# A change to a kernel

A Trainium2 kernel in raw Bass. Each change is traced through the code before it is run; then its result is given, and at the end why.

## The inputs

From the reference program:

~~~python
kernel_name = 'mk_cond_resid_d2_seqx_r8_66e575'
~~~

The reference program's inputs, by name, type and shape:

~~~text
x: float32 [8, 128, 512]
itok_B_0_15: int32 [8]
itok_Bx16_0_63: int32 [8, 16]
itok_B_207_1644: int32 [8]
L0_cond_weight: float32 [16, 512, 512]
L1_cond_Wq: float32 [4096, 512]
L1_cond_Wk: float32 [1024, 512]
L1_cond_Wv: float32 [1024, 512]
L1_cond_Wo: float32 [512, 4096]
L1_cond_q_norm_w: float32 [128]
L1_cond_k_norm_w: float32 [128]
L1_cond_k_cache: float32 [64, 32, 8, 128]
L1_cond_v_cache: float32 [64, 32, 8, 128]
~~~

## The kernel

This version passes the check below. Parts that the changes do not touch are left out, as marked.

~~~python
from contextlib import ExitStack
import numpy as np
import concourse.bass as bass
from concourse import mybir
F32 = mybir.dt.float32
F32R = mybir.dt.float32r
BF16 = mybir.dt.bfloat16
F16 = mybir.dt.float16
I32 = mybir.dt.int32
ALU = mybir.AluOpType
ACT = mybir.ActivationFunctionType
P = 128
NB = 8
NK = 8
G = 4
HID = 512
D = 128
NT = 4
NPG = 16
PSZ = 32
KEYS = 640
NU = NB * NK
# ... lines 23 to 38 left out
ROOT_D = float(np.sqrt(D))
T_BANK = (0, 1, 0, 0, 1)
NL = NB + 1
# ... lines 42 to 47 stand in the diff
NGRP = NPG // 4
HI_ACT = {(0, 6): (0, 1), (0, 7): (1, 0), (0, 8): (1, 1), (0, 9): (1, 1),
# ... lines 50 to 57 left out
    for hk in range(NK):
# ... lines 59 to 66 left out
def copies_of(period, act=False):
    if not 0 <= period < len(COPY_SP):
        return []
    first = sum(COPY_SP[:period]) + sum(COPY_ACT[:period]) + (COPY_SP[period] if act else 0)
    return [((k // NGRP + NL) % NB, k % NGRP)
            for k in range(first, first + (COPY_ACT if act else COPY_SP)[period])]
def build(nc, x, xt, lw, wall, kv, ids_lens, table, pages, qkw, consts, iota, out):
    with ExitStack() as ctx:
        def sb(name, shape, dt=F32):
            return ctx.enter_context(nc.sbuf_tensor(name, shape, dt))
        def pb(name, shape, dt=F32):
            return ctx.enter_context(nc.psum_tensor(name, shape, dt))
        def sem(name):
            return ctx.enter_context(nc.semaphore(name))
# ... lines 81 to 95 left out
        raw = sb("raw", [P, 4 * HID + 256])
        m1 = sb("m1", [P, G, D])
        m2 = sb("m2", [P, G, D])
        k1 = sb("k1", [P, D])
        k2 = sb("k2", [P, D])
        qh = sb("qh", [P, 2, G * P], F32R)
# ... lines 102 to 115 stand in the diff
        ssq = sb("ssq", [P, 2, 8])
# ... lines 117 to 143 left out
        lws = first[:, HID:5 * HID].rearrange("p (t n) -> p t n", t=4)
        upper = pr[:, G - G * (NA % 2):2 * G - G * (NA % 2), :].rearrange("p g k -> p (g k)")
        lws1 = upper[:, 0:2048].rearrange("p (t n) -> p t n", t=4)
        xts1 = upper[:, 2048:2560].rearrange("p (t n) -> p t n", t=4)
# ... lines 148 to 156 stand in the diff
            return a.bitcast(F16).rearrange("p (k n) -> p k n", n=P)
        ring_rest = pr[:, RING:2 * G, :].rearrange("p g k -> p (g k)")
# ... lines 159 to 164 stand in the diff
        T = pb("T", [P, 2, 512])
        O = pb("O", [P, 512])
# ... lines 167 to 172 stand in the diff
                                          slots("d_rawk", 2), slots("d_rawv", 2))
        d_lw = [slots("d_lwa", 4), slots("d_lwb", 1)]
        d_out = sem("d_out")
        d_copy = slots("d_copy", NB)
        d_k, d_v, d_mask, d_lenc, d_rows = (slots("d_k", 2), slots("d_v", 2), slots("d_mask", 2),
                                            sem("d_lenc"), sem("d_rows"))
        d_t1 = [slots("d_t1a", 2), slots("d_t1b", 2)]
        d_t2 = [slots("d_t2a", 2), slots("d_t2b", 2)]
        c_id0, c_ident, c_mhalf, c_mask_new = (sem("c_id0"), sem("c_ident"), sem("c_mhalf"),
                                               sem("c_mask_new"))
        c_ilf, c_tabf, c_kidx, c_kidx1, c_pos, c_ang, c_sin, c_cos = (
            sem("c_ilf"), sem("c_tabf"), sem("c_kidx"), sem("c_kidx1"), sem("c_pos"), sem("c_ang"), sem("c_sin"),
            sem("c_cos"))
        c_rope, c_ropep, c_ropew, c_lenc, c_rows = (sem("c_rope"), sem("c_ropep"), sem("c_ropew"),
                                                    sem("c_lenc"), sem("c_rows"))
        l_mm, l_add, l_t, l_hi, l_lo = (sem("l_mm"), sem("l_add"), sem("l_t"), sem("l_hi"),
                                        sem("l_lo"))
        w_hi, w_lo = slots("w_hi", NWC), slots("w_lo", NWC)
        p_q, p_kv, p_qt, p_kt, p_s, p_t, p_pv, p_y = (
            sem("p_q"), sem("p_kv"), sem("p_qt"), sem("p_kt"), sem("p_s"), sem("p_t"), sem("p_pv"),
            sem("p_y"))
# ... lines 194 to 207 stand in the diff
        kt_regs = [nc.sync.alloc_register(f"page{j}") for j in range(4)]
        id_reg = nc.sync.alloc_register("id")
        copy_regs = [nc.scalar.alloc_register(f"copied{j}") for j in range(12)]
        def bc(src, n):
            return src.unsqueeze(0).broadcast_to([P, n])
        def place(u):
            return (u - NA) % 2
        def slot(u, g):
            return G * place(u) + g if u < NA else (G * (u - NA) + g) % RING
        def lower16(u, g):
            part = slice(g % 2 * (KEYS // 2), (g % 2 + 1) * (KEYS // 2))
            return pr[:, slot(u, g - g % 2), part].bitcast(F16)
        def turned_at(u, t):
            if u == LAST:
# ... lines 222 to 236 stand in the diff
            if v >= 2 and t == 0:
                e.wait_ge(g_kc, v - 1)
# ... lines 239 to 248 left out
        def copy_page(e, b, k, number):
            rows = slice(2 if b >= NL - NB else 4, 2 * NK)
            e.dma_start(copy[rows, b, k, :].rearrange("r (s n) -> s r n", s=16),
                        kv[rows, bass.ds(number, 1), :].rearrange("r a (s n) -> (a s) r n", s=16)
                        ).then_inc(d_copy[b], 16)
        def load_k(e, v):
# ... lines 255 to 261 stand in the diff
        def l0_in(b):
# ... lines 263 to 291 left out
        def _(e):
# ... lines 293 to 326 left out
            def load_v(v):
# ... lines 328 to 335 stand in the diff
                if pair == 0:
                    if u == NA:
                        e.wait_ge(l_mm, NB)
# ... lines 339 to 345 stand in the diff
                    upper16[:, 2 * pair:2 * pair + 2, :].rearrange("p g k -> p (g k)")
                ).then_inc(d_t1[u % 2][pair], 16)
            def turn_lower(u, pair):
                if pair == 0:
# ... lines 350 to 356 stand in the diff
                    pr[:, slot(u, 2 * pair), :].bitcast(F16)
                ).then_inc(d_t2[u % 2][pair], 16)
# ... lines 359 to 387 left out
            for i in range(0, NA):
# ... lines 389 to 391 left out
                if i + 2 < NL:
                    for t in range(NT):
                        load_kt(e, kt_regs, i + 2, t)
                        if t == (1 if i else 0) and i + 3 < NB:
                            load_x(i + 3)
# ... lines 397 to 407 stand in the diff
                    turn_lower(i - 1, 1)
                if i + 1 < NU:
                    load_mask(i + 1)
                if i - 3 >= NU - NB:
                    store(i - 3)
                next_weights(i)
                if i == NA:
# ... lines 415 to 422 stand in the diff
            for half in range(2):
                e.wait_ge(v_y, NU + half)
# ... lines 425 to 428 left out
        def _(e):
            def gather_v(v, t):
                hk, b = divmod(v, NB)
                if t == 0:
# ... lines 433 to 443 stand in the diff
                ).then_inc(d_rawv[v % 2], 16)
            def minus(dst, src, hi):
                return e.tensor_tensor(dst, src, hi.bitcast(F32), ALU.subtract)
            def split_w(period, place):
                for hk, c in at_period(LO_POOL, period, place):
                    e.wait_ge(w_hi[c], hk + 1)
                    minus(wl[:, wl_cols(hk, c)], w_raw(hk, c), wh[:, wh_cols(hk, c)]
                          ).then_inc(w_lo[c], 1)
            def norm(u, g):
# ... lines 453 to 481 stand in the diff
                    e.wait_ge(p_s, 4 * (j - 1))
                minus(kl[:, j % 2, 0:512], rawk[raw_at(j)], kh[:, j % 2, 0:512]).then_inc(g_kc, 1)
            def q_sum(j):
                e.wait_ge(v_qm2, j + 1)
                e.tensor_tensor(m1[:, :, :], m1[:, :, :], m2[:, :, :], ALU.add).then_inc(q_added, 1)
# ... lines 487 to 503 left out
            def rope_part(n, part):
                src = sn if part < 2 else cs
                wt, scale = ((qw_s, -1.0), (kw_s, ROOT_D))[n]
                half = slice(64 * (part % 2), 64 * (part % 2) + 64)
                dst = tab[:, 2:NB, 2 * n + (part < 2), half]
                wv = wt[:, half].unsqueeze(1).broadcast_to([P, NB - 2, 64])
                e.wait_ge(c_sin if part < 2 else c_cos, 1)
                e.wait_ge(d_small, 16)
                e.tensor_tensor(dst, src[:, 2:NB, :], wv, ALU.mult).then_inc(c_ropew, 1)
                e.wait_ge(c_ropew, {0: 1, 2: 2, 3: 3}[part])
                e.tensor_scalar(dst, dst, -scale if part == 1 else scale, 1.0, ALU.mult,
                                ALU.mult).then_inc(c_ropep, 1)
            e.memset(ident[:, :], 0.0).then_inc(c_id0, 1)
            e.wait_ge(c_id0, 1)
# ... lines 518 to 523 stand in the diff
                gather_v(0, t)
            for t in range(2):
# ... lines 526 to 534 stand in the diff
                split_w(i, 0)
# ... lines 536 to 540 left out
                keys_lo(j)
# ... lines 542 to 550 stand in the diff
                if 0 <= i < NA:
                    for g in range(3):
                        norm(i, g)
                split_w(i, 1)
# ... lines 555 to 560 left out
            for i in range(NA + 1, NU + 1):
                j, w = i + 1, i - 1
                nxt = j < NU
                split_w(i, 0)
# ... lines 565 to 581 stand in the diff
                return e.activation(dst, src, ACT.Copy)
            def split_chunk(hk, c):
                e.wait_ge(d_w[c], 16 * (hk + 1))
                wait_products(e, NWC * hk + c - NWH)
                rounded(wh[:, wh_cols(hk, c)], w_raw(hk, c)).then_inc(w_hi[c], 1)
            def split_w(period, place):
                for hk, c in at_period(HI_ACT, period, place):
                    split_chunk(hk, c)
            def l0_hi(b):
                e.wait_ge(l_t, b + 1)
# ... lines 592 to 625 stand in the diff
                else:
                    e.wait_ge(d_k[j % 2], 16 * ((j - NL) // 2 + 1))
                if j >= 2:
                    e.wait_ge(p_s, 4 * (j - 1))
                rounded(kh[:, j % 2, 0:512], rawk[raw_at(j)]).then_inc(a_kc, 1)
            def q_squares(j):
                e.wait_ge(v_qm2, j + 1)
                for r in range(G):
                    part = Q[:, r * D:(r + 1) * D]
                    made = e.activation(part, part, ACT.Square, accum_out=ssq[:, j % 2, r:r + 1])
                made.then_inc(a_sqq, 1)
            def k_squares(j):
# ... lines 638 to 647 stand in the diff
                    first_page = NPG * b + 4 * t
# ... lines 649 to 652 left out
                return pages_of
# ... lines 654 to 663 stand in the diff
                             scale=rc[:, u % 2, g:g + 1]).then_inc(a_f1, 1)
            def norm_last(g):
                e.wait_ge(v_rc, 2 * LAST + 1)
                e.activation(pr[:, slot(LAST, g), :], pr[:, slot(LAST, g), :], ACT.Copy,
                             scale=rc[:, LAST % 2, g:g + 1]).then_inc(a_norm, 1)
            def q_hi(j):
                e.wait_ge(p_qt, j + 1)
                if j >= 2:
                    e.wait_ge(p_s, 4 * (j - 1))
                rounded(qh[:, j % 2, :], T[:, 1, :]).then_inc(a_q, 1)
# ... lines 674 to 676 left out
            def exp(u, g):
                e.wait_ge(v_max, 4 * u + g + 1)
                e.activation(pr[:, slot(u, g), :], pr[:, slot(u, g), :], ACT.Exp,
                             bias=nb[:, u % 2, g:g + 1], scale=-1.0,
                             accum_out=sm[:, u % 2, g:g + 1]).then_inc(a_exp, 1)
# ... lines 682 to 706 left out
            for i in range(-1, NA + 1):
                j, w, o, lb = i + 1, i - 1, i - 2, i + 2
                real, turn = i >= 0, w >= 0
# ... lines 710 to 720 left out
                if turn:
                    p_hi(w, 0)
# ... lines 723 to 733 stand in the diff
                    copy_page(e, *place)
# ... lines 735 to 757 left out
                if real:
                    exp(i, 3)
                for place in copied[3 * len(copied) // 4:4 * len(copied) // 4]:
# ... lines 761 to 767 stand in the diff
                    upper_plane(w, 2)
                    upper_plane(w, 3)
                if real:
                    exp(i, 0)
                if nxt:
                    q_squares(j)
                if o == LAST:
                    last_output_hi(0)
# ... lines 776 to 784 stand in the diff
                if nxt:
                    q_hi(j)
                if i + 2 < NU:
                    load_k(e, i + 2)
                if i < LAST:
# ... lines 790 to 825 stand in the diff
                      ).then_inc(w_lo[c], 1)
            def split_w(period, place):
                for hk, c in at_period(LO_DVE, period, place):
                    split_chunk(hk, c)
            def rope_part(n, part, rest):
                src = sn if part < 2 else cs
                wt, scale = ((qw_s, -1.0), (kw_s, ROOT_D))[n]
# ... lines 833 to 894 left out
            def norm_last(g):
                e.wait_ge(v_rc, 2 * LAST + 2)
                e.tensor_scalar(pr[:, slot(LAST, g), :], pr[:, slot(LAST, g), :],
                                rc[:, LAST % 2, g:g + 1], None, ALU.mult).then_inc(v_norm, 1)
            def lower_plane(u, g):
                e.wait_ge(a_f1, G * (u - NA) + g + 1)
                if g % 2:
                    e.wait_ge(v_f2, G * (u - NA) + g)
                e.scalar_tensor_tensor(
# ... lines 904 to 921 stand in the diff
                e.tensor_tensor(acc[:, NB - 1, part], acc[:, NB - 1, part], last_y(half), ALU.add
# ... lines 923 to 939 left out
            def first_q_sum():
                e.wait_ge(v_qm2, 1)
                e.tensor_tensor(m1[:, :, :], m1[:, :, :], m2[:, :, :], ALU.add).then_inc(q_added, 1)
            def k_products(j):
                e.wait_ge(a_vn, j + 1)
# ... lines 945 to 947 left out
                    e.wait_ge(c_rope, 8)
# ... lines 949 to 959 stand in the diff
                else:
                    e.wait_ge(g_krst0, 1)
                e.wait_ge(v_km, j + 1)
                e.tensor_tensor_reduce(k1[:, :], k1[:, :], k2[:, :], rst[:, j % 2, 4:5], 3e38,
                                       ALU.add, ALU.min, kmin[:, :]).then_inc(v_kadd, 1)
            def q_lo(j):
                e.wait_ge(a_q, j + 1)
                minus(ql[:, j % 2, :], T[:, 1, :], qh[:, j % 2, :]).then_inc(v_q, 1)
# ... lines 968 to 988 left out
            for b in range(NB):
                made = e.tensor_scalar(ang[:, b, :], inv_s, posf[:, b:b + 1], None, ALU.mult)
# ... lines 991 to 1018 left out
            for i in range(-1, NA + 1):
                j, w, o, lb = i + 1, i - 1, i - 2, i + 2
                turn = w >= 0
                if i == 2:
# ... lines 1023 to 1028 stand in the diff
                    l0_lo(1)
                q_products(j)
# ... lines 1031 to 1034 left out
                if turn:
                    p_lo(w, 0)
                if i >= 0:
                    largest(i, 1)
                if turn:
# ... lines 1040 to 1046 stand in the diff
                if i == NA:
                    scaled_recip(i, 0)
# ... lines 1049 to 1056 left out
                if 0 <= i < NA:
                    recip(i, slice(0, 3))
                if 2 < lb < NB:
                    l0_add(lb)
                if i >= 0:
                    largest(i, 3)
                if i == NA:
                    lower_plane(i, 0)
                if turn:
                    p_lo(w, 3)
                    p_lo(w, 4)
# ... lines 1068 to 1079 left out
                elif i == NA:
                    lower_plane(i, 1)
                    scaled_recip(i, 1)
                if o >= 0:
# ... lines 1084 to 1090 stand in the diff
                    lower_plane(w, 2)
                if nxt:
# ... lines 1093 to 1103 left out
                if w == LAST:
                    for t in range(1, 5):
# ... lines 1106 to 1112 stand in the diff
                elif i == LAST:
                    recip(i, slice(0, 2))
                if real:
                    largest(i, 2)
                if nxt:
                    k_sum(j)
                if i < LAST:
                    lower_plane(i, 0)
# ... lines 1121 to 1126 stand in the diff
                split_w(i, 1)
                if i < LAST:
                    lower_plane(i, 1)
                elif i == LAST:
# ... lines 1131 to 1144 left out
        def _(e):
            def three(dst, lh, ll, rh, rl, first, last):
                e.matmul(dst, lh, rh, start=first, stop=False)
                e.matmul(dst, lh, rl, start=False, stop=False)
                return e.matmul(dst, ll, rh, start=False, stop=last)
            def four_turned(dst, tiles):
                for i, tile in enumerate(tiles):
                    made = e.transpose(dst[:, i * P:(i + 1) * P], tile, ident[:, :])
                return made
            def l0_part(b, t):
                xs, ws = l0_in(b)
# ... lines 1156 to 1162 stand in the diff
                    e.wait_ge(d_lw[b % 2][t], 16 * (b // 2 + 1))
                made = e.matmul(l0_bank(b), xs[:, t, :], ws[:, t, :], start=(t == 0), stop=(t == 3))
                if t == 3:
                    made.then_inc(l_mm, 1)
# ... lines 1167 to 1187 left out
            def project_kv(v):
# ... lines 1189 to 1194 left out
                for t in range(4):
                    hi = wh_cols(hk, 4 + t // 2).start + t % 2 * 256
                    lo = wl_cols(hk, 4 + t // 2).start + t % 2 * 256
                    made = three(KV[:, 0:256], xh[:, t, x_cols(b)], xl[:, t, x_cols(b)],
                                 wh[:, hi:hi + 256], wl[:, lo:lo + 256], t == 0, t == 3)
                made.then_inc(p_kv, 1)
            def scores(u, g):
                qs = slice(g * P, (g + 1) * P)
                def part(l, r, first, last):
                    for a in range(2):
                        made = e.matmul(S[:, a, 0:320], l[:, u % 2, qs],
# ... lines 1206 to 1210 left out
                if u or g:
                    e.wait_ge(v_max, 4 * u + g)
                part(qh, kh, True, False)
                if g == 0:
                    e.wait_ge(g_kc, u + 1)
                    e.wait_ge(v_kn, u + 1)
                part(qh, kl, False, False)
                if g == 0:
                    e.wait_ge(v_q, u + 1)
                part(ql, kh, False, True).then_inc(p_s, 1)
# ... lines 1221 to 1226 stand in the diff
                    e.wait_ge(v_p, 5 * u + t if t == 3 else 5 * u + 1)
                elif t == 4:
                    e.wait_ge(v_q, u + 3)
                four_turned(T[:, T_BANK[t], :], [pr[:, slot(u, g), t * P:(t + 1) * P]
                                                 for g in range(G)]).then_inc(p_t, 1)
            def turn_last(t):
# ... lines 1233 to 1235 left out
                elif t == 1:
                    e.wait_ge(v_q, NU)
                elif t == 2:
                    e.wait_ge(v_max, 4 * NU)
                elif t == 4:
                    e.wait_ge(v_p, 5 * NA + 1)
# ... lines 1242 to 1276 stand in the diff
                    e.wait_ge(v_kn, NU)
                if r in (0, 2) and half == 0:
                    e.wait_ge(v_o, NU + r // 2)
                hi = wh_cols(NK - 1, 6 + r).start + 256 * half
                lo = wl_cols(NK - 1, 6 + r).start + 256 * half
                made = three(last_y(half), oh[:, r * P:(r + 1) * P], ol[:, r * P:(r + 1) * P],
                             wh[:, hi:hi + 256], wl[:, lo:lo + 256], r == 0, r == 3)
                if r == 3:
                    made.then_inc(p_y, 1)
# ... lines 1286 to 1321 left out
            for i in range(-1, NA + 1):
                j, w, o, lb = i + 1, i - 1, i - 2, i + 2
                turn, last = w >= 0, o >= 0
# ... lines 1325 to 1343 left out
                    scores(i, 2)
                if turn:
                    turn_p(w, 2)
                turn_q(j)
                if lb == 1:
                    l0_part(1, 0)
                    turn_k(j)
                    for t in range(1, 4):
                        l0_part(1, t)
                elif lb == 2:
# ... lines 1354 to 1373 left out
                if turn:
                    times_v(w, 3)
                if last:
# ... lines 1377 to 1382 stand in the diff
                scores(i, 0)
                if nxt:
# ... lines 1385 to 1389 left out
                if nxt:
                    project_kv(j)
                else:
                    scores(i, 1)
# ... lines 1394 to 1399 stand in the diff
                if nxt:
# ... lines 1401 to 1474 left out
~~~

## The check

Each version is built for the chip and then run in the instruction-level simulator with its race detector on. The run must end, and the outputs must be finite and agree with the reference within bounds. A version can fail by a data race, a semaphore race, a deadlock, NaN or inf, wrong values, a read of memory that it has not written, or a refusal by the build. The simulator fills memory that was never written with NaN and refuses most reads of bytes that still belong to an earlier tile. The race detector takes semaphore waits and drains, with what follows from them, as order. Queue order serves between TensorE's matmuls and transposes, except in the row-tile case below; on another engine it does not order a compute instruction's write after an earlier compute instruction's read, whatever the distance. It also counts as data races, when nothing orders them, two engines on one PSUM bank and 32-partition quadrant, reads included; two matmuls from different row tiles of one tiling mode into one bank and quadrant; and two Pool instructions in which different Q7 cores both read or both write the same 16 partitions, the cores being counted from each operand's start partition. A wait on an engine's compute instruction covers its earlier compute instructions. Most reads of SBUF or PSUM bytes last written under another tensor's name are refused, padding included.

## Change 1, to the kernel above

~~~diff
--- before.py
+++ after.py
@@ -42,6 +42,8 @@
 NA = 8
 LAST = NU - 1
 PS = 4096.0
+V_UP = 204.0 * 2 ** 23
+V_DOWN = 38.0 * 2 ** 23
 RING = 6
 COPY_SP = (0, 1, 1, 1, 1, 1, 1, 2, 0, 1, 1, 1, 1, 1)
 COPY_ACT = (2, 2, 3, 2, 2, 3, 3, 2, 1, 0, 0, 0, 0, 0)
@@ -102,14 +104,19 @@
         ql = sb("ql", [P, 2, G * P], F32R)
         kh = sb("kh", [P, 2, KEYS], F32R)
         kl = sb("kl", [P, 2, KEYS], F32R)
-        vh = sb("vh", [P, 2, NT, D], F32R)
-        vl = sb("vl", [P, 2, NT, D], F32R)
-        vnh = sb("vnh", [P, 3, D], F32R)
-        vnl = sb("vnl", [P, 3, D], F32R)
+        vraw = sb("vraw", [P, 3, (NT + 1) * D])
+        vh = sb("vh", [P, 2, NT + 1, D], F16)
+        vl = sb("vl", [P, 2, NT + 1, D], F16)
+        vjunk = sb("vjunk", [P, (NT + 1) * D], BF16)
+        vss = sb("vss", [P, 2], BF16)
+        vexp = sb("vexp", [P, 2], I32)
+        vsc = sb("vsc", [P, 2], I32)
+        vrc = sb("vrc", [P, 4], I32)
+        ones = sb("ones", [P, P], BF16)
         pr = sb("pr", [P, 2 * G, KEYS])
         turned = sb("turned", [P, 5, G * P], F16)
-        pth = sb("pth", [P, 3, G * P], F32R)
-        ptl = sb("ptl", [P, 3, G * P], F32R)
+        pth = sb("pth", [P, 3, G * P], F16)
+        ptl = sb("ptl", [P, 3, G * P], F16)
         oh = sb("oh", [P, G * P], F32R)
         ol = sb("ol", [P, G * P], F32R)
         ident = sb("ident", [P, P])
@@ -148,9 +155,7 @@
         spare = wraw[:, NWC * WC:NWL * WC]
         lws3 = spare[:, 0:2048].rearrange("p (t n) -> p t n", t=4)
         xts3 = spare[:, 2048:2560].rearrange("p (t n) -> p t n", t=4)
-        rawk = [raw[:, 2 * HID * n:2 * HID * n + HID] for n in range(2)]
-        rawv = [raw[:, 2 * HID * n + HID:2 * HID * (n + 1)].rearrange("p (t d) -> p t d", t=NT)
-                for n in range(2)]
+        rawk = [raw[:, HID * n:HID * n + HID] for n in range(2)]
         upper16 = raw[:, 2 * HID:2 * HID + G * KEYS // 2].bitcast(F16).rearrange(
             "p (g k) -> p g k", g=G)
         def plane(a):
@@ -159,6 +164,12 @@
         planes = ((plane(first[:, 0:5 * HID // 2]), plane(first[:, 5 * HID // 2:5 * HID])),
                   (plane(ring_rest), turned[:, :, :].rearrange("p t n -> p (t n)").rearrange(
                       "p (k n) -> p k n", n=P)))
+        def raw_v(u):
+            return vraw[:, u % 3, :].rearrange("p (t d) -> p t d", t=NT + 1)
+        def v_scale(u):
+            return vsc[:, u % 2:u % 2 + 1].bitcast(F32)
+        def v_back(u):
+            return vrc[:, u % 4:u % 4 + 1].bitcast(F32)
         def plane_tile(u, which, t):
             return planes[place(u)][which].rearrange("p (g t) n -> p g t n", g=G)[:, :, t, :]
         S = pb("S", [P, 2, 512])
@@ -167,6 +178,7 @@
         Q = pb("Q", [P, 512])
         KV = pb("KV", [P, 512])
         Y = pb("Y", [P, 512])
+        v_total_at = T[:, 0, 0:1]
         d_ids, d_small, d_tab, d_page, d_iota = (sem("d_ids"), sem("d_small"), sem("d_tab"),
                                                  sem("d_page"), sem("d_iota"))
         d_w, d_xt, d_x, d_rawk, d_rawv = (slots("d_w", NWC), slots("d_xt", 2), slots("d_x", 2),
@@ -194,14 +206,16 @@
         a_sqk, a_vn, a_sqq, a_exp, a_kc, a_kn, a_q, a_p, a_o = (
             sem("a_sqk"), sem("a_vn"), sem("a_sqq"), sem("a_exp"), sem("a_kc"), sem("a_kn"),
             sem("a_q"), sem("a_p"), sem("a_o"))
-        v_max, v_rc, v_qm1, v_qm2, v_km, v_vn, v_kadd = (
-            sem("v_max"), sem("v_rc"), sem("v_qm1"), sem("v_qm2"), sem("v_km"), sem("v_vn"),
-            sem("v_kadd"))
+        v_max, v_rc, v_qm1, v_qm2, v_km, v_kadd = (
+            sem("v_max"), sem("v_rc"), sem("v_qm1"), sem("v_qm2"), sem("v_km"), sem("v_kadd"))
         v_kn, v_q, v_p, v_o, v_y = sem("v_kn"), sem("v_q"), sem("v_p"), sem("v_o"), sem("v_y")
         g_vhi, g_vlo, g_kc, g_var, g_rst, g_norm = (
             sem("g_vhi"), sem("g_vlo"), sem("g_kc"), sem("g_var"), sem("g_rst"), sem("g_norm"))
         q_added, g_kvar0, g_krst0 = sem("q_added"), sem("g_kvar0"), sem("g_krst0")
-        v_sm, a_f1, v_f2, g_pl = sem("v_sm"), sem("a_f1"), sem("v_f2"), sem("g_pl")
+        v_sm, a_f1, v_f2 = sem("v_sm"), sem("a_f1"), sem("v_f2")
+        c_ones, a_vss, p_vt, v_exp, g_vs, g_vr, g_vm = (
+            sem("c_ones"), sem("a_vss"), sem("p_vt"), sem("v_exp"), sem("g_vs"), sem("g_vr"),
+            sem("g_vm"))
         a_norm, v_norm = sem("a_norm"), sem("v_norm")
         copy = nc.dram_tensor("cache_rows", (2 * NK, NB, NPG, PSZ * D), F32, kind="Internal").ap()
         mask_rows = nc.dram_tensor("mask_rows", (NB, NT * P), BF16, kind="Internal").ap()
@@ -222,15 +236,17 @@
                 return S[:, t - 2, :] if t in (2, 3) else T[:, t % 2, :]
             return T[:, T_BANK[t], :]
         def p_place(parts, u, t):
-            if u == LAST and t >= 3:
-                return (qh, ql)[parts][:, t - 3, :]
+            if u == LAST:
+                return planes[1][parts].rearrange("p k n -> p (k n)")[:, G * P * t:G * P * (t + 1)]
             return (pth, ptl)[parts][:, (5 * u + t) % 3, :]
+        def turned_part(u, t):
+            return 5 * (NA if u == LAST else u) + t
         def last_o(half):
             return Q[:, 0:256] if half == 0 else S[:, 0, 256:512]
         def last_y(half):
             return KV[:, 0:256] if half == 0 else O[:, 256:512]
         def raw_at(u):
-            return place(u) if u < NA else 0
+            return u % 2
         def taken(u):
             return 16 * ((u - NA) // 2 + 1)
         def load_kt(e, regs, v, t):
@@ -255,7 +271,7 @@
             hk, b = divmod(v, NB)
             if v < NL + NB:
                 e.wait_ge(d_copy[b], 16 * NPG)
-            e.wait_ge(g_kc, v - 1 if v <= NA else v)
+            e.wait_ge(g_kc, v - 1)
             e.dma_start(rawk[raw_at(v)].rearrange("d (k r) -> d k r", r=PSZ),
                         copy[2 * hk + 1, b].rearrange("k (d r) -> d k r", r=PSZ)
                         ).then_inc(d_k[v % 2], 16)
@@ -328,8 +344,8 @@
                 hk, b = divmod(v, NB)
                 if v < NL + NB:
                     e.wait_ge(d_copy[b], 16 * NPG)
-                e.wait_ge(g_vlo, v - 1 if v <= NA else v)
-                e.dma_start(rawv[raw_at(v)], copy[2 * hk, b].rearrange(
+                e.wait_ge(g_vlo, v - 2)
+                e.dma_start(raw_v(v)[:, 0:NT, :], copy[2 * hk, b].rearrange(
                     "k (r d) -> (k r) d", d=D).rearrange("(t p) d -> p t d", p=P)
                             ).then_inc(d_v[v % 2], 16)
             def turn_upper(u, pair):
@@ -339,7 +355,7 @@
                     elif u == NA + 1:
                         e.wait_ge(p_t, 5 * NA)
                     else:
-                        e.wait_ge(a_p, 5 * (u - 2) + 5)
+                        e.wait_ge(p_pv, 5 * (u - 2) + 5)
                 e.wait_ge(a_f1, G * (u - NA) + 2 * pair + 2)
                 e.dma_start_transpose(
                     planes[place(u)][0][:, 10 * pair:10 * pair + 10, :],
@@ -350,7 +366,7 @@
                     if u == NA:
                         e.wait_ge(l_mm, NB)
                     elif u >= NA + 2:
-                        e.wait_ge(g_pl, 5 * (u - 2 - NA) + 5)
+                        e.wait_ge(p_pv, 5 * (u - 2) + 5)
                 e.wait_ge(v_f2, G * (u - NA) + 2 * pair + 2)
                 e.dma_start_transpose(
                     planes[place(u)][1][:, 10 * pair:10 * pair + 10, :],
@@ -397,11 +413,7 @@
                 else:
                     load_k(e, i + 2)
                 for n, (b, t) in enumerate(copies_of(i)):
-                    if n == 2 and NL <= i + 2 < NA:
-                        load_v(i + 2)
                     copy_pages(b, t)
-                if len(copies_of(i)) <= 2 and NL <= i + 2 < NA:
-                    load_v(i + 2)
             for i in range(NA, NU + 2):
                 if NA <= i - 1 < LAST:
                     turn_upper(i - 1, 1)
@@ -415,8 +427,8 @@
                     load_k(e, i + 2)
                 for b, t in copies_of(i):
                     copy_pages(b, t)
-                if NL <= i < NU:
-                    load_v(i)
+                if NL <= i + 1 < NU:
+                    load_v(i + 1)
                 if i < LAST:
                     turn_upper(i, 0)
                     turn_lower(i, 0)
@@ -433,11 +445,11 @@
                     e.wait_ge(c_kidx, 1)
                     if hk == 1:
                         e.wait_ge(c_kidx1, 1)
-                    if v >= 2:
-                        e.wait_ge(g_vlo, v - 1)
+                    if v >= 3:
+                        e.wait_ge(g_vlo, v - 2)
                 rows_of = (kidx, kidx1)[hk]
                 e.indirect_dma_start(
-                    out=rawv[raw_at(v)][:, t, :], out_offset=None,
+                    out=raw_v(v)[:, t, :], out_offset=None,
                     in_=kv.rearrange("c a (r d) -> (c a r) d", d=D),
                     in_offset=bass.IndirectOffsetOnAxis(
                         ap=rows_of[:, NT * b + t:NT * b + t + 1], axis=0)
@@ -453,29 +465,23 @@
                 e.wait_ge(v_rc, 2 * u + (2 if g == 3 else 1))
                 e.tensor_scalar(pr[:, slot(u, g), :], pr[:, slot(u, g), :], rc[:, u % 2, g:g + 1],
                                 1.0, ALU.mult, ALU.mult).then_inc(g_norm, 1)
-            def p_lo(u, t):
-                i = 5 * u + t
-                if t == 0:
-                    for pair in range(2):
-                        e.wait_ge(d_t2[u % 2][pair], taken(u))
-                e.wait_ge(p_pv, i - 2)
-                if u == NA and t < 3:
-                    e.wait_ge(v_p, 5 * NA)
-                e.tensor_scalar(ptl[:, i % 3, :].rearrange("p (g n) -> p g n", g=G),
-                                plane_tile(u, 1, t), 1.0 / PS, 1.0, ALU.mult, ALU.mult
-                                ).then_inc(g_pl, 1)
-            def values_hi(u):
-                if u < NL:
-                    e.wait_ge(d_rawv[u % 2], 64 * (u // 2 + 1))
-                else:
-                    e.wait_ge(d_v[u % 2], 16 * ((u - NL) // 2 + 1))
+            def values(u):
+                e.wait_ge(v_exp, u + 1)
+                e.tensor_scalar(vsc[:, u % 2:u % 2 + 1], vexp[:, u % 2:u % 2 + 1], -1.0, V_UP,
+                                ALU.mult, ALU.add).then_inc(g_vs, 1)
+                e.tensor_scalar(vrc[:, u % 4:u % 4 + 1], vexp[:, u % 2:u % 2 + 1], 1.0, V_DOWN,
+                                ALU.mult, ALU.add).then_inc(g_vr, 1)
+                e.wait_ge(g_vs, u + 1)
+                e.tensor_scalar(raw_v(u), raw_v(u), v_scale(u), 1.0, ALU.mult, ALU.mult
+                                ).then_inc(g_vm, 1)
                 if u >= 2:
                     e.wait_ge(p_pv, 5 * (u - 1))
-                e.tensor_scalar(vh[:, u % 2, :, :], rawv[raw_at(u)], 1.0, 1.0, ALU.mult, ALU.mult
+                e.wait_ge(g_vm, u + 1)
+                e.tensor_scalar(vh[:, u % 2, :, :], raw_v(u), 1.0, 1.0, ALU.mult, ALU.mult
                                 ).then_inc(g_vhi, 1)
-            def values_lo(u):
                 e.wait_ge(g_vhi, u + 1)
-                minus(vl[:, u % 2, :, :], rawv[raw_at(u)], vh[:, u % 2, :, :]).then_inc(g_vlo, 1)
+                e.tensor_tensor(vl[:, u % 2, :, :], raw_v(u), vh[:, u % 2, :, :], ALU.subtract
+                                ).then_inc(g_vlo, 1)
             def keys_lo(j):
                 e.wait_ge(a_kc, j + 1)
                 if j >= 2:
@@ -518,6 +524,7 @@
             e.affine_select(out=ident[:, :], in_=ident[:, :], compare_op=ALU.not_equal, fill=1.0,
                             base=0, pattern=[[-1, P]], channel_multiplier=1).then_inc(c_ident, 1)
             e.memset(mhalf[:, :], -0.5).then_inc(c_mhalf, 1)
+            e.memset(ones[:, :], 1.0).then_inc(c_ones, 1)
             e.memset(mask[:, :, NT * P:KEYS], 0.0).then_inc(c_mask_new, 1)
             e.wait_ge(c_mhalf, 1)
             for t in range(NT):
@@ -526,9 +533,8 @@
                 gather_v(1, t)
             for i in range(-1, NA + 1):
                 j = i + 1
-                if 0 < i < NA:
-                    values_hi(i)
-                    values_lo(i)
+                if i > 0:
+                    values(i - 1)
                 if 1 < j < NL:
                     gather_v(j, 0)
                     gather_v(j, 1)
@@ -542,9 +548,6 @@
                 if i == -1:
                     gather_v(1, 2)
                     gather_v(1, 3)
-                elif i == 0:
-                    values_hi(i)
-                    values_lo(i)
                 if 1 < j < NL:
                     gather_v(j, 2)
                     gather_v(j, 3)
@@ -565,17 +568,10 @@
                 if nxt:
                     keys_lo(j)
                     q_sum(j)
-                values_hi(w)
                 if nxt:
                     scales(j)
-                values_lo(w)
-                if w < LAST:
-                    for t in range(3):
-                        p_lo(w, t)
+                values(w)
                 split_w(i, 1)
-                if w < LAST:
-                    p_lo(w, 3)
-                    p_lo(w, 4)
         @block.scalar
         def _(e):
             def rounded(dst, src):
@@ -592,34 +588,26 @@
                 rounded(xh[:, :, x_cols(b)], Q[:, :].rearrange("p (t n) -> p t n", t=4)
                         ).then_inc(l_hi, 1)
             def p_hi(u, t):
-                i = 5 * u + t
-                if u < NA:
-                    e.wait_ge(p_t, i + 1)
-                elif u == LAST:
-                    e.wait_ge(p_t, 5 * NA + t + 1)
-                elif t == 0:
-                    for pair in range(2):
-                        e.wait_ge(d_t1[u % 2][pair], taken(u))
-                if u == LAST and t >= 3:
-                    e.wait_ge(p_s, 4 * (u + t - 3))
-                elif i >= 3:
-                    e.wait_ge(p_pv, i - 2)
-                if u < NA or u == LAST:
-                    rounded(p_place(0, u, t), turned_at(u, t)).then_inc(a_p, 1)
-                else:
-                    e.activation(pth[:, i % 3, :].rearrange("p (g n) -> p g n", g=G),
-                                 plane_tile(u, 0, t), ACT.Copy, scale=1.0 / PS).then_inc(a_p, 1)
+                e.wait_ge(p_t, turned_part(u, t) + 1)
+                if u == LAST:
+                    e.wait_ge(p_pv, 5 * (LAST - 1))
+                elif 5 * u + t >= 3:
+                    e.wait_ge(p_pv, 5 * u + t - 2)
+                e.activation(p_place(0, u, t), turned_at(u, t), ACT.Copy, scale=PS).then_inc(a_p, 1)
             def output_hi(o):
                 e.wait_ge(p_pv, 5 * o + 5)
                 if o >= 1:
                     e.wait_ge(p_y, 4 * o)
-                rounded(oh[:, :], O[:, :]).then_inc(a_o, 1)
+                e.wait_ge(g_vr, o + 1)
+                e.activation(oh[:, :], O[:, :], ACT.Copy, scale=v_back(o)).then_inc(a_o, 1)
             def last_output_hi(half):
                 e.wait_ge(p_pv, 5 * LAST + 1 + half)
                 if half == 0:
                     e.wait_ge(p_y, 4 * LAST)
+                    e.wait_ge(g_vr, NU)
                 part = slice(256 * half, 256 * half + 256)
-                rounded(oh[:, part], last_o(half)).then_inc(a_o, 1)
+                e.activation(oh[:, part], last_o(half), ACT.Copy, scale=v_back(LAST)
+                             ).then_inc(a_o, 1)
             def keys_hi(j):
                 if j < NL:
                     e.wait_ge(d_rawk[j % 2], 256 * (j // 2 + 1))
@@ -638,10 +626,21 @@
                 e.wait_ge(p_kv, j + 1)
                 e.activation(KV[:, 384:512], KV[:, 0:128], ACT.Square,
                              accum_out=ssq[:, j % 2, 4:5]).then_inc(a_sqk, 1)
-            def new_v_hi(j):
+            def new_v(j):
                 if j >= 3:
-                    e.wait_ge(p_pv, 5 * (j - 2))
-                rounded(vnh[:, j % 3, :], KV[:, 128:256]).then_inc(a_vn, 1)
+                    e.wait_ge(g_vlo, j - 2)
+                rounded(raw_v(j)[:, NT, :], KV[:, 128:256]).then_inc(a_vn, 1)
+            def v_squares(u):
+                if u < NL:
+                    e.wait_ge(d_rawv[u % 2], 64 * (u // 2 + 1))
+                else:
+                    e.wait_ge(d_v[u % 2], 16 * ((u - NL) // 2 + 1))
+                if u >= 2:
+                    e.wait_ge(p_vt, u - 1)
+                e.wait_ge(a_vn, u + 1)
+                with nc.allow_low_precision(reason="picks a power of two alone"):
+                    e.activation(vjunk[:, :], vraw[:, u % 3, :], ACT.Square,
+                                 accum_out=vss[:, u % 2:u % 2 + 1]).then_inc(a_vss, 1)
             def copied_pages(period):
                 pages_of = []
                 for n, (b, t) in enumerate(copies_of(period, act=True)):
@@ -654,10 +653,7 @@
             def upper_plane(u, g):
                 n = u - NA
                 e.wait_ge(v_rc, 2 * (NA + n) + g // 2 + 1)
-                if n == 0:
-                    e.wait_ge(g_kc, NA)
-                    e.wait_ge(g_vlo, NA)
-                else:
+                if n > 0:
                     e.wait_ge(d_t1[(u - 1) % 2][g // 2], taken(u - 1))
                     e.wait_ge(v_f2, G * (n - 1) + g + 1)
                 e.activation(upper16[:, g, :], pr[:, slot(u, g), :], ACT.Copy,
@@ -723,11 +719,12 @@
                     p_hi(w, 1)
                 if i == -1:
                     k_squares(j)
-                    new_v_hi(j)
+                    new_v(j)
                 q_squares(j)
                 if i >= 0:
+                    v_squares(i)
                     k_squares(j)
-                    new_v_hi(j)
+                    new_v(j)
                 if real:
                     exp(i, 1)
                 for place in copied[1 * len(copied) // 4:2 * len(copied) // 4]:
@@ -761,7 +758,7 @@
                     copy_page(e, *place)
             for i in range(NA + 1, NU + 2):
                 j, w, o = i + 1, i - 1, i - 2
-                real, nxt, turn = i < NU, j < NU, w < NU
+                real, nxt = i < NU, j < NU
                 if nxt:
                     keys_hi(j)
                 if w < LAST:
@@ -776,9 +773,11 @@
                     last_output_hi(1)
                 elif w != LAST:
                     output_hi(o)
+                if real:
+                    v_squares(i)
                 if nxt:
                     k_squares(j)
-                    new_v_hi(j)
+                    new_v(j)
                 if real:
                     exp(i, 1)
                 split_w(i, 0)
@@ -790,36 +789,35 @@
                     upper_plane(i, 0)
                 elif i == LAST:
                     norm_last(0)
-                    p_hi(w, 0)
                     exp(i, 2)
                     norm_last(1)
-                    p_hi(w, 1)
                     exp(i, 3)
-                if turn and i != LAST:
+                if w == LAST:
                     p_hi(w, 0)
-                if w == LAST:
                     output_hi(w - 1)
-                if turn and i != LAST:
                     p_hi(w, 1)
                 if i < LAST:
                     exp(i, 2)
-                if turn:
+                if w == LAST:
                     p_hi(w, 2)
                 if nxt:
                     new_k_hi(j)
                 if i < LAST:
                     upper_plane(i, 1)
-                if turn:
+                if w == LAST:
                     p_hi(w, 3)
                 if i < LAST:
                     exp(i, 3)
                 split_w(i, 1)
-                if turn:
+                if w == LAST:
                     p_hi(w, 4)
         @block.vector
         def _(e):
             def minus(dst, src, hi):
                 return e.tensor_tensor(dst, src, hi.bitcast(F32), ALU.subtract)
+            def less_scaled(dst, src, scale, hi):
+                return e.scalar_tensor_tensor(out=dst, in0=src, scalar=scale, in1=hi.bitcast(F32),
+                                              op0=ALU.mult, op1=ALU.subtract)
             def split_chunk(hk, c):
                 e.wait_ge(w_hi[c], hk + 1)
                 minus(wl[:, wl_cols(hk, c)], w_raw(hk, c), wh[:, wh_cols(hk, c)]
@@ -904,18 +902,25 @@
                     out=lower16(u, g), in0=pr[:, slot(u, g), :], scalar=rc[:, u % 2, g:g + 1],
                     in1=upper16[:, g, :], op0=ALU.mult, op1=ALU.subtract).then_inc(v_f2, 1)
             def p_lo(u, t):
-                i = 5 * u + t
-                e.wait_ge(a_p, i + 1)
-                minus(p_place(1, u, t), turned_at(u, t), p_place(0, u, t)).then_inc(v_p, 1)
+                e.wait_ge(a_p, turned_part(u, t) + 1)
+                e.scalar_tensor_tensor(out=p_place(1, u, t), in0=turned_at(u, t), scalar=PS,
+                                       in1=p_place(0, u, t), op0=ALU.mult, op1=ALU.subtract
+                                       ).then_inc(v_p, 1)
+            def v_exponent(u):
+                e.wait_ge(p_vt, u + 1)
+                if u >= 2:
+                    e.wait_ge(g_vr, u - 1)
+                e.tensor_scalar(vexp[:, u % 2:u % 2 + 1], v_total_at.bitcast(I32), 24, 23,
+                                ALU.logical_shift_right, ALU.logical_shift_left).then_inc(v_exp, 1)
             def q_part(v, which):
                 return tab[:, v % NB, which, :].unsqueeze(1).broadcast_to([P, G, D])
             def output_lo(o):
                 e.wait_ge(a_o, o + 1)
-                minus(ol[:, :], O[:, :], oh[:, :]).then_inc(v_o, 1)
+                less_scaled(ol[:, :], O[:, :], v_back(o), oh[:, :]).then_inc(v_o, 1)
             def last_output_lo(half):
                 e.wait_ge(a_o, NU + half)
                 part = slice(256 * half, 256 * half + 256)
-                minus(ol[:, part], last_o(half), oh[:, part]).then_inc(v_o, 1)
+                less_scaled(ol[:, part], last_o(half), v_back(LAST), oh[:, part]).then_inc(v_o, 1)
             def last_add(half):
                 e.wait_ge(p_y, 4 * LAST + 1 + half)
                 part = slice(256 * half, 256 * half + 256)
@@ -949,11 +954,6 @@
                 e.tensor_tensor(k1[:, :], KV[:, 0:128], tab[:, j % NB, 2, :], ALU.mult)
                 e.tensor_tensor(halves(k2[:, :])[:, ::-1, :], halves(KV[:, 0:128]),
                                 halves(tab[:, j % NB, 3, :]), ALU.mult).then_inc(v_km, 1)
-            def new_v_lo(j):
-                e.wait_ge(a_vn, j + 1)
-                if j >= 3:
-                    e.wait_ge(p_pv, 5 * (j - 2))
-                minus(vnl[:, j % 3, :], KV[:, 128:256], vnh[:, j % 3, :]).then_inc(v_vn, 1)
             def k_sum(j):
                 if j:
                     e.wait_ge(g_rst, j + 1)
@@ -1023,6 +1023,8 @@
                     key_rows_1()
                 if o >= 0:
                     output_lo(o)
+                if turn:
+                    v_exponent(w)
                 if i >= 0:
                     largest(i, 0)
                 if i == 0:
@@ -1040,7 +1042,6 @@
                     p_lo(w, 1)
                 split_w(i, 0)
                 k_products(j)
-                new_v_lo(j)
                 if i == 0:
                     for part in range(2):
                         rope_part(1, part, 1)
@@ -1084,7 +1085,9 @@
                     add_output(o)
             for i in range(NA + 1, NU + 2):
                 j, w, o = i + 1, i - 1, i - 2
-                real, nxt, turn = i < NU, j < NU, w < NU
+                real, nxt = i < NU, j < NU
+                if w == NA:
+                    v_exponent(w)
                 if real:
                     largest(i, 0)
                 if w < LAST:
@@ -1106,7 +1109,6 @@
                         p_lo(w, t)
                 split_w(i, 0)
                 if nxt:
-                    new_v_lo(j)
                     k_products(j)
                 if i < LAST:
                     scaled_recip(i, 0)
@@ -1121,6 +1123,7 @@
                 if nxt:
                     q_lo(j)
                 if real:
+                    v_exponent(i)
                     largest(i, 3)
                 if nxt:
                     new_k_lo(j)
@@ -1156,7 +1159,8 @@
                 if t == 0:
                     e.wait_ge(d_xt[b % 2], 16 * (b // 2 + 1))
                     if b >= 4:
-                        e.wait_ge(v_vn, b)
+                        e.wait_ge(v_km, b)
+                        e.wait_ge(a_vn, b)
                     elif b >= 1:
                         e.wait_ge(l_add, b)
                 if b == 0 or t == 0:
@@ -1221,6 +1225,7 @@
             def turn_p(u, t):
                 if t == 0:
                     e.wait_ge(g_norm, 4 * u + 4)
+                    e.wait_ge(v_exp, u + 1)
                 if t < 2 and u >= 1:
                     e.wait_ge(v_p, 5 * (u - 1) + 4 + t)
                 elif t in (2, 3):
@@ -1242,35 +1247,42 @@
                 four_turned(turned_at(LAST, t),
                             [pr[:, slot(LAST, g), t * P:(t + 1) * P] for g in range(G)]
                             ).then_inc(p_t, 1)
+            def v_total(u):
+                if u == 0:
+                    e.wait_ge(c_ones, 1)
+                e.wait_ge(a_vss, u + 1)
+                if 1 <= u <= NA:
+                    e.wait_ge(v_p, 5 * u - 1)
+                elif u > NA:
+                    e.wait_ge(v_exp, u)
+                e.matmul(v_total_at, ones[:, :], vss[:, u % 2:u % 2 + 1], start=True, stop=True
+                         ).then_inc(p_vt, 1)
             def times_v(u, t):
-                i = 5 * u + t
                 if t == 0:
                     e.wait_ge(g_vlo, u + 1)
-                    e.wait_ge(v_vn, u + 1)
                     if u >= 1:
                         e.wait_ge(v_o, u)
+                    if u >= NA:
+                        for pair in range(2):
+                            e.wait_ge(d_t1[u % 2][pair], taken(u))
+                            e.wait_ge(d_t2[u % 2][pair], taken(u))
                 if u < NA:
-                    e.wait_ge(v_p, i + 1)
+                    e.wait_ge(v_p, 5 * u + t + 1)
+                    ph, pl = p_place(0, u, t), p_place(1, u, t)
                 else:
-                    e.wait_ge(a_p, i + 1)
-                    e.wait_ge(g_pl, i + 1 - 5 * NA)
-                hi = vh[:, u % 2, t, :] if t < NT else vnh[:, u % 3, :]
-                lo = vl[:, u % 2, t, :] if t < NT else vnl[:, u % 3, :]
-                three(O[:, :], hi, lo, pth[:, i % 3, :], ptl[:, i % 3, :], t == 0, t == 4
+                    ph, pl = plane_tile(u, 0, t), plane_tile(u, 1, t)
+                three(O[:, :], vh[:, u % 2, t, :], vl[:, u % 2, t, :], ph, pl, t == 0, t == NT
                       ).then_inc(p_pv, 1)
             def last_times_v(t, half):
                 u, part = LAST, slice(256 * half, 256 * half + 256)
                 if t == 0 and half == 0:
                     e.wait_ge(g_vlo, NU)
-                    e.wait_ge(v_vn, NU)
                     e.wait_ge(a_sqq, NU)
                 if half == 0:
-                    e.wait_ge(v_p, 5 * NA + t + 1)
-                hi = vh[:, u % 2, t, :] if t < NT else vnh[:, u % 3, :]
-                lo = vl[:, u % 2, t, :] if t < NT else vnl[:, u % 3, :]
-                made = three(last_o(half), hi, lo, p_place(0, u, t)[:, part],
-                             p_place(1, u, t)[:, part], t == 0, t == 4)
-                if t == 4:
+                    e.wait_ge(v_p, turned_part(u, t) + 1)
+                made = three(last_o(half), vh[:, u % 2, t, :], vl[:, u % 2, t, :],
+                             p_place(0, u, t)[:, part], p_place(1, u, t)[:, part], t == 0, t == NT)
+                if t == NT:
                     made.then_inc(p_pv, 1)
             def last_project(r, half):
                 if r == 0 and half == 0:
@@ -1377,6 +1389,8 @@
                     project_o(o, 3)
                 if turn:
                     times_v(w, 4)
+                if i >= 0:
+                    v_total(i)
             for i in range(NA + 1, NU):
                 j, w, o = i + 1, i - 1, i - 2
                 nxt = j < NU
@@ -1394,6 +1408,7 @@
                 scores(i, 2)
                 if nxt:
                     turn_q(j)
+                v_total(i)
                 for r in range(G if nxt else 2):
                     project_o(o, r)
                 scores(i, 3)
~~~

### Trace

1. The hunks, in order.
- Constants `V_UP`, `V_DOWN`.
- `vh`, `vl`, `pth`, `ptl` become F16; `vnh`, `vnl` go; `vraw` (3 slots), `vjunk`, `vss`, `vexp`, `vsc`, `vrc`, `ones` are new.
- `rawk` at `raw` columns 0 and 512; `rawv` goes.
- Views `raw_v` (u%3), `v_scale` (u%2), `v_back` (u%4), `v_total_at` (bank T0).
- `v_vn`, `g_pl` go; seven semaphores are new.
- `p_place(LAST)` moves to `planes[1]`; `turned_part`; `raw_at` is u%2.
- `load_k` waits `g_kc` v-1; `load_v` waits `g_vlo` v-2.
- `turn_upper`, `turn_lower` wait on `p_pv`.
- SP issues `load_v(i + 1)`.
- Pool: gathers into `raw_v`; `values` replaces `values_hi`, `values_lo`, `p_lo`; `ones` memset; loops.
- ScalarE: `p_hi` scales by PS; outputs scale by `v_back`; `new_v`, `v_squares`; `upper_plane` loses two waits; loops.
- VectorE: `less_scaled`, `p_lo`, `v_exponent`; `new_v_lo` goes.
- TensorE: `l0_part` and `turn_p` waits, `v_total`, `times_v` reads the planes.

2. Space. Added: 7680 + 5120 + 1280 + 256 and a few dozen bytes. Removed: 8192 + 3072 + 6144. SBUF use shrinks; PSUM gains no tensor.

3. Does `upper16` still overlap a raw buffer? It starts at column 1024; `rawk` ends at 1024. The two waits dropped from `upper_plane` guarded that overlap only. `load_k(v)` reuses the slot and `d_k[v % 2]` of v-2; `g_kc >= v - 1` is `keys_lo(v-2)`, which waited `a_kc`.

4. `vraw` slots. Unit v reuses the slot of v-3. Gather, `load_v` and `new_v` all wait `g_vlo >= v - 2`, the subtract of `values(v-3)`: v=3 waits 1, v=9 waits 7, v=63 waits 61. ScalarE's read in `v_squares(v-3)` lies upstream through `a_vss`, `p_vt`, `v_exp`. All 640 columns are written before `v_squares`: four tiles behind `d_rawv` or `d_v`, the fifth behind `e.wait_ge(a_vn, u + 1)`. Gathers cover units 0 to 8; `load_v` runs i=8 to 62, units 9 to 63.

5. Three slots, two DMA semaphores: can unit v's increments meet the wait for v-2? `g_vlo >= v - 2` alone covers only v-3. On Pool, trip i runs `values(i - 1)`, that is unit j-2, before `gather_v(j, 0)`; its `v_exp >= j - 1` follows `v_squares(j-2)` and its `d_rawv` wait. On SP, v=9 and 10 are first uses. For v=11 (i=10) `turn_upper(9, 1)` comes first and waits `a_f1 >= 8`, `upper_plane(9, 3)`, issued after `v_squares(9)`. The same holds to i=62, so the increments stay behind the waits.

6. Bank T0. The Trainium skill, "PSUM — Partial Sum Buffer", states that two engines on one bank and quadrant collide, whatever the columns. `T_BANK` puts t=0, 2, 3 in T0. `v_total(1)` waits `v_p >= 4`, `p_lo(0, 3)`, the last T0 reader, itself behind `a_p`; `v_exponent(0)` is earlier on VectorE and is covered. `v_total(8)` waits 39, `p_lo(7, 3)`. `turn_p(u, 0)` waits `v_exp >= u + 1`. From u=9, `v_total` waits `v_exp >= u`. VectorE counts units 0 to 7, then 8 under `w == NA`, then 9 to 63, in order. `q_hi` and `q_lo` use T1. The target of `turn_k`, earlier users of T0 and the t=0 wait of `turn_last` are left out. `turn_last(4)` waits `v_p >= 41`.

7. Small buffers.
- `vss`: `p_vt >= u - 1` closes the overwrite.
- `vjunk`: `new_v(u)` follows `v_squares(u-1)`, so the `a_vn` wait covers it.
- `vexp`: `g_vr >= u - 1` covers both Pool reads of unit u-2.
- `vsc`: its reader in `values(u-2)` was awaited through `g_vm`.
- `vrc`: `output_lo(u-4)` belongs to trip u-2, before `v_exponent(u)`, and waited `a_o`; its place in the second loop is left out. Reads come behind `g_vr >= o + 1`, VectorE's through `a_o`.
- `vh`, `vl`: `p_pv >= 5 * (u - 1)`; `times_v(u-2)` had waited `g_vlo`, covering Pool's own read of `vh`.
- `ones`: `c_ones`.
Every Pool operand starts at partition 0, so each core keeps its 16 partitions.

8. Planes. TensorE now reads them, and the transposes for u wait `p_pv >= 5 * (u - 2) + 5`: u=10 waits 45, `times_v(8, 4)`. `taken(8)` = `taken(9)` = 16, `taken(10)` = 32. For LAST, `planes[1]` was last used by unit 61; `5 * (LAST - 1)` = 310 is `times_v(61, 4)`. Each plane holds 2560 F16 values (1280 F32 of `pr`, or 5 × 512), matching t=0 to 4. `a_p` stands at 40 after unit 7, and `p_hi(63, t)` brings 41+t, equal to `turned_part + 1`; `v_p` counts alike. The dropped `p_s` wait guarded `qh`, no longer written there.

9. KV bank. `k_products` waits `a_vn >= j + 1`, so ScalarE's read comes first. `l0_part` waits `v_km` and `a_vn`, the remaining printed readers. The waits of `project_kv` are left out.

10. Is there a cycle? First loop: `v_total(w)` ends TensorE trip w and needs `v_squares(w)`, whose gathers Pool issued earlier. VectorE trip w+1 runs `output_lo(w-1)`, needing `g_vr` from Pool trip w, then `v_exponent(w)`. `values(w)` needs `times_v(w-2)`. Every edge points backwards. Second loop: `v_total(i)` needs `load_v(i)` from SP trip i-1, which needs `values(i-3)`. `turn_upper(i, 0)` needs `times_v(i-2)`, whose transposes SP issued earlier in its stream. ScalarE's lines around `output_hi` in the first loop and the place of `times_v` in the second are left out.

11. Values. The ones-matmul gives every partition the total of squares, with biased exponent E. `vexp` is k·2^23, k = E//2. `vsc` is (204-k)·2^23, the float 2^(77-k); `vrc` is 2^(k-89). These integers have few significant bits and stay below 2^31, so they are exact in fp32. The product is 2^-12, cancelling PS = 4096. Worst case E = 2k+1: |v| < 2^(k-62.5), scaled below 2^14.5 ≈ 23170, inside F16. Probabilities times PS stay at most 4096. The old code divided the planes by PS, so they already carry it. Hi plus lo keeps about 22 bits.

12. Legality. Pool touches SBUF only. `v_exponent` and the two `scalar_tensor_tensor` forms take one PSUM input. Narrow writes all go to SBUF. Both matmul operands are F16, or both BF16; `vss` starts on a 2-byte boundary. The BF16 accumulator sits inside `allow_low_precision`. The Trainium skill, "DVE: scalar operands, raw-bit mode, write accounting and state across instructions", states that shifts are exact in raw-bit mode. On Pool's I32 `tensor_scalar` with float constants, and on a 4 × 128 strided moving operand into 512 columns, the Trainium skill does not say.

13. Weighing. No printed line yields a race, a cycle, an unwritten read or an overflow. The riskiest new access is `v_total_at` in T0, closed by `e.wait_ge(v_exp, u + 1)` in `turn_p` and `e.wait_ge(v_p, 5 * u - 1)` in `v_total`. The remaining risks are a build refusal of the operands in step 12, then a T0 conflict in omitted lines. The version is expected to pass.

Verdict before the run: it passes the check (chance of passing: 66 in 100).

### Result

The version passed the check. It also gave the right result on a Trainium2 chip.

## Why change 1 passed

A near version failed with a data race:

~~~text
PsumBankConflict: PSUM bank conflict (core 0): DVE READ(S) and the earlier PE WRITE(S) both use PSUM bank 0, partitions 0-31, and nothing orders them: the earlier instruction is PE instruction #144 and engine DVE is only synchronized with PE instructions through #139.
Prior Instruction I-12616 :  PE Matmult wait:S[a_vss]>=1 out=[dt.float32@S_set+320:[[1024, 128], [1, 1]]] in=[dt.bfloat16@vss_set:[[2, 128], [1, 1]], dt.bfloat16@ones_set:[[128, 128], [1, 128]]] start_tensor_calc=True stop_tensor_calc=True tile_size=(128, 128) tile_position=(0, 0)  update:S[p_vt]++1
[cut]
~~~

From that version to this one (the hunks that bear on the fault; 7 others are left out):

~~~diff
--- before.py
+++ after.py
@@ -179,5 +179,5 @@
         KV = pb("KV", [P, 512])
         Y = pb("Y", [P, 512])
-        v_total_at = S[:, 0, 320:321]
+        v_total_at = T[:, 0, 0:1]
         d_ids, d_small, d_tab, d_page, d_iota = (sem("d_ids"), sem("d_small"), sem("d_tab"),
                                                  sem("d_page"), sem("d_iota"))
@@ -1085,5 +1086,7 @@
             for i in range(NA + 1, NU + 2):
                 j, w, o = i + 1, i - 1, i - 2
-                real, nxt, turn = i < NU, j < NU, w < NU
+                real, nxt = i < NU, j < NU
+                if w == NA:
+                    v_exponent(w)
                 if real:
                     largest(i, 0)
@@ -1223,4 +1226,5 @@
                 if t == 0:
                     e.wait_ge(g_norm, 4 * u + 4)
+                    e.wait_ge(v_exp, u + 1)
                 if t < 2 and u >= 1:
                     e.wait_ge(v_p, 5 * (u - 1) + 4 + t)
~~~

The tightest place is the one-column matmul in `v_total`, which needs a PSUM bank that other engines also read. The check counts two engines on one bank and 32-partition quadrant as a race when nothing orders them, whatever the columns; the Trainium skill, "PSUM — Partial Sum Buffer", states that on the chip two engines there at the same time collide, whatever the columns.

The near version set `v_total_at = S[:, 0, 320:321]`. `scores` writes only `0:320`, so the bytes were disjoint but the bank was shared. The message names that matmul, I-12616 (`S_set+320`, `wait:S[a_vss]>=1`, unit 0), against a later DVE read of `S` in bank 0. It does not name the reader. It is likely `largest`, whose body is not printed: it probably waits on `p_s`, which covers no matmul issued after that `scores` call (synchronized through #139, the write was #144).

This version uses `T[:, 0, 0:1]` and fences it on both sides. Before the write of units 1 to `NA`, `e.wait_ge(v_p, 5 * u - 1)` covers `p_lo(u - 1, 3)`, the last printed reader of T bank 0 (`T_BANK` t = 0, 2, 3), and ScalarE's read through `a_p`; above `NA`, `e.wait_ge(v_exp, u)` covers the previous `v_exponent`. `v_exponent` reads behind `e.wait_ge(p_vt, u + 1)`, and `turn_p` overwrites the bank only after `e.wait_ge(v_exp, u + 1)`. Removing any single wait: not run.

The trace in hindsight. Step 6 decided it: it applied the bank and quadrant rule to `v_total_at` and closed both sides, with `v_p` 4 for unit 1 and 39 for unit 8, and `v_exp` in `turn_p`. Steps 6, 9 and 10 rested on left-out lines (`turn_k`'s target, `turn_last`'s first wait, `project_kv`'s waits, loop positions), as did step 7 for `vrc`. The pass settles those for the check. The build and the chip run settle step 12's doubts: Pool's I32 `tensor_scalar` with float constants and the strided moving operand were accepted and gave the right result.

To carry over. When a change parks a small matmul output in spare columns of an existing PSUM tensor, list every ScalarE and VectorE access to that bank and quadrant, and find a semaphore wait between the matmul and each one, before and after; disjoint columns give no protection.
